# A change to a kernel

A Trainium2 kernel in raw Bass. Each change is traced through the code before it is run; then its result is given, and at the end why.

## The inputs

From the reference program:

~~~python
kernel_name = 'mk_perceiver_d1_seqx_r2_0fbcc1'
~~~

The reference program's inputs, by name, type and shape:

~~~text
x: float32 [1, 256, 512]
ctx_1024: float32 [1, 25088, 512]
L0_xattn_Wk: float32 [512, 512]
L0_xattn_Wv: float32 [512, 512]
L0_xattn_bv: float32 [512]
L0_xattn_Wq: float32 [512, 512]
L0_xattn_bq: float32 [512]
L0_xattn_Wo: float32 [512, 512]
L0_xattn_bo: float32 [512]
L0_attn_W1: float32 [512, 512]
L0_attn_W2: float32 [512, 512]
L0_attn_bias: float32 [512]
L0_attn_embeddings_table: float32 [21, 512]
L0_ffn_router_w: float32 [8, 512]
L0_ffn_expert_bias: float32 [8]
L0_ffn_w1: float32 [8, 1024, 512]
L0_ffn_w3: float32 [8, 1024, 512]
L0_ffn_w2: float32 [8, 512, 1024]
L0_ffn_sw1: float32 [2, 1024, 512]
L0_ffn_sw3: float32 [2, 1024, 512]
L0_ffn_sw2: float32 [2, 512, 1024]
~~~

## The kernel

This version passes the check below. Parts that the changes do not touch are left out, as marked.

~~~python
from contextlib import ExitStack
import math
import concourse.bass as bass
from concourse import mybir
P = 128
F32 = mybir.dt.float32
F16 = mybir.dt.float16
U32 = mybir.dt.uint32
ALU = mybir.AluOpType
ACT = mybir.ActivationFunctionType
AX = mybir.AxisListType
D = 512
DC = D // P
TOK = 256
TB = TOK // P
# ... lines 16 to 21 left out
FIRST = 9
TAPS = 21
SPLIT_TAP = 5
PE_TAPS = [(3, j) for j in range(1, TAPS)] + [(2, j) for j in range(SPLIT_TAP, TAPS)]
PAIRED = 18
LATER = range(PAIRED, TAPS)
# ... lines 28 to 31 left out
NE = 8
NS = 2
NX = NS + NE
ND = NS + 2
NC = NX - ND
CAPS = [2 * ((2 * TOK // (r + 1) + 1) // 2) for r in range(NE - NC, NE)]
WIDE = max(CAPS)
OFFS = [sum(CAPS[:r]) for r in range(NC + 1)]
HID = 1024
HB = HID // P
HH = HID // 2
PIECE = 2048
PIECES = 3 * 4096 // PIECE
RING = 2 * PIECES + 2
SEQ = [0, 1, 9, 2, 8, 3, 7, 4, 6, 5]
# ... lines 47 to 53 stand in the diff
          6: {0: [(7, 2)], 2: [(7, 3)], 7: [(7, 4)]},
          7: {0: [(7, 5)], 2: [(8, 0)], 3: [(8, 1)], 4: [(8, 2)], 5: [(8, 3)], 6: [(8, 4)], 7: [(8, 5)]},
          8: {0: [(9, 0)], 2: [(9, 1)], 4: [(9, 2)], 5: [(9, 3)], 7: [(9, 4)]},
          9: {4: [(9, 5)]}}
SC = 1.0 / math.sqrt(D)
LN_P = 12 * math.log(2.0)
WSC = 64.0
EPS = 1e-5
def need(eng, sem, count):
    if not (isinstance(count, int) and count <= 0):
        eng.wait_ge(sem, count)
def perceiver_kernel(nc, x, ctx_nat, ctx_t, wmats, bq, bv, bo, bias, table, router, ebias, wexp, out):
    with ExitStack() as keep:
        def sb(name, shape, dt, stack=keep):
            return stack.enter_context(nc.sbuf_tensor(name, shape, dt))
        def sem(name):
            return keep.enter_context(nc.semaphore(name))
        ident = sb("ident", [P, P], F32)
        mid_rows = ExitStack()
        x1 = sb("x1", [P, TB, D], F32, mid_rows)
        bo_b = sb("bo_b", [P, D], F32, mid_rows)
        bias_b = sb("bias_b", [P, D], F32, mid_rows)
# ... lines 76 to 78 left out
        ebias_b = sb("ebias_b", [P, NE], F32)
        bq_sb = sb("bq_sb", [P, DC], F32)
        bv_sb = sb("bv_sb", [P, DC], F32)
        table_sb = sb("table_sb", [P, DC, TAPS], F32)
        router_sb = sb("router_sb", [P, DC, NE], F32)
# ... lines 84 to 98 left out
        ones16 = sb("ones16", [P, P], F16)
# ... lines 100 to 108 left out
        comb = sb("comb", [P, TB, NX], F32)
# ... lines 110 to 122 left out
        placeT = sb("placeT", [P, NC + 1, TOK], F16)
# ... lines 124 to 127 left out
        yh = sb("yh", [P, 2, D], F16)
        yl = sb("yl", [P, 2, D], F16)
# ... lines 130 to 145 left out
        land = sb("land", [P, DC // 2, D], F32, att)
# ... lines 147 to 156 left out
        xpad = sb("xpad", [P, DC, TAPS - 1 + TOK], F32, memory)
        memory.close()
        wraw4 = sb("wraw4", [P, PIECE], F32)
        memory_end = sb("memory_end", [P, DC * (TAPS - 1 + 2 * TOK) - PIECE], F32)
        t2 = sb("t2", [P, DC, TOK], F32)
        macc = sb("macc", [P, TB, D], F32)
        xTh = sb("xTh", [P, DC, TOK], F16)
        xTl = sb("xTl", [P, DC, TOK], F16)
        mid = ExitStack()
        t1h = sb("t1h", [P, DC, TOK], F16, mid)
        t1l = sb("t1l", [P, DC, TOK], F16, mid)
        xph = sb("xph", [P, DC, TAPS - 1 + TOK], F16, mid)
        xpl = sb("xpl", [P, DC, TAPS - 1 + TOK], F16, mid)
        mid.close()
        sil = sb("sil", [P, 2, TOK], F32)
        hf = sb("hf", [P, 4, TOK], F32)
        hh = sb("hh", [P, 4, TOK], F16)
        hl = sb("hl", [P, 4, TOK], F16)
        mid_end = sb("mid_end", [P, 2 * (TAPS - 1) * DC // 2], F32)
        wl = sb("wl", [P, 2, PIECES, PIECE], F16)
        xn = prob[:, :, 0:D]
        x_sb = rawN[:, 1, 4:6, :]
# ... lines 179 to 185 stand in the diff
        def cols(bank):
            return ps[:, bank:bank + 2, :].rearrange("p a (b t) -> p (a b) t", t=TOK)
        def square(m):
            parts = wts[:, m].rearrange("p c n -> p (c n)").bitcast(F16).rearrange("p (s c n) -> p s c n", s=2, n=D)
            return parts[:, 0], parts[:, 1]
        landing = [wraw[:, k] for k in range(4)] + [wraw4[:], wraw5[:]]
        tokens = [TOK if col < ND else CAPS[col - ND] for col in SEQ]
        gathers = [e for e in range(NX) if SEQ[e] >= ND]
        turn_of = {e: k for k, e in enumerate(gathers)}
        def spans(e):
            return [(q * P, min(tokens[e], q * P + P)) for q in range((tokens[e] + P - 1) // P)]
        def slab(n):
            n %= RING
            if n < 2 * PIECES:
                return wh[:, n // PIECES, n % PIECES], wl[:, n // PIECES, n % PIECES]
# ... lines 201 to 206 stand in the diff
            return [t[:, (c % 2) * HID + b * P:(c % 2) * HID + (b + 1) * P] for t in slab(PIECES * e + 2 * m + c // 2)]
        def w2(e, b):
            return [t[:, (b % 4) * D:(b % 4 + 1) * D] for t in slab(PIECES * e + 4 + b // 4)]
        s_x = [sem(f"s_x{b}") for b in range(TB)]
        s_wq = [sem(f"s_wq{i}") for i in range(2)]
        s_again = sem("s_again")
# ... lines 213 to 218 left out
        s_small = sem("s_small")
# ... lines 220 to 224 left out
        s_xph = sem("s_xph")
        s_xpl = sem("s_xpl")
        s_x3 = sem("s_x3")
# ... lines 228 to 234 stand in the diff
        s_iota = sem("s_iota")
        s_init = sem("s_init")
        s_dve = sem("s_dve")
        s_stats = sem("s_stats")
        s_mean = sem("s_mean")
        s_var = sem("s_var")
        s_std = sem("s_std")
        s_norm = sem("s_norm")
# ... lines 243 to 249 stand in the diff
        s_qh = sem("s_qh")
        s_ql = sem("s_ql")
        s_hiT = sem("s_hiT")
# ... lines 253 to 279 left out
        s_placed = sem("s_placed")
# ... lines 281 to 283 left out
        s_yh = sem("s_yh")
        s_yl = sem("s_yl")
        s_cs = sem("s_cs")
# ... lines 287 to 294 left out
        s_h2 = sem("s_h2")
        s_Y = sem("s_Y")
        s_macc = sem("s_macc")
        s_out = sem("s_out")
        PAIR_TILES = [(0, 2), (2, 4), (4, 6), (6, 7)]
        tok_view = lambda a: a.rearrange("o (b p) d -> p (o b) d", p=P)
        block = keep.enter_context(nc.Block())
        @block.sync
        def _(sp):
            sp.dma_start(x_sb[:, 0], tok_view(x)[:, 0]).then_inc(s_x[0], 16)
            sp.dma_start(wts[:, 0, 0:2], wmats[0][:, 0:2]).then_inc(s_wq[0], 16)
            sp.dma_start(wts[:, 1], wmats[1]).then_inc(s_wk, 16)
            def load_t(g, slot):
                sp.dma_start(rawT[:, slot], ctx_t[g]).then_inc(s_rawT[slot], 16)
            def load_n(g, slot):
                sp.dma_start(rawN[:, slot], ctx_nat[g]).then_inc(s_rawN[slot], 16)
            def split_t(count):
                sp.wait_ge(s_hiT, 4 * count)
                sp.wait_ge(s_loT, 4 * count)
            def split_n(count):
                sp.wait_ge(s_hiN, 4 * count)
                sp.wait_ge(s_loN, 4 * count)
# ... lines 317 to 324 stand in the diff
                need(sp, s_sql, k)
                c = 2 * (k % 2)
                sp.dma_start(land[:], wmats[2 + k // 2][:, c:c + 2]).then_inc(s_land, 16)
            def turn(n, b):
                sp.wait_ge(s_ph, 2 * n + b + 1)
                need(sp, s_PV, 2 * n + b - 1)
                sp.dma_start_transpose(pTh[:, :, b * P:(b + 1) * P], ph[:, b]).then_inc(s_pT[b], 16)
                sp.wait_ge(s_pl, 2 * n + b + 1)
                sp.dma_start_transpose(pTl[:, :, b * P:(b + 1) * P], pl[:, b]).then_inc(s_pT[b], 16)
            def window(n, par, more_t=True, more_n=True, square=None):
# ... lines 335 to 341 left out
                if square is not None:
# ... lines 343 to 346 left out
            sp.wait_ge(s_qh, 2)
            sp.wait_ge(s_ql, 2)
            load_n(1, 1)
            turn(0, 0)
            for n in range(1, NG):
                if n == FIRST:
                    sp.dma_start(x1[:], tok_view(x)).then_inc(s_again, 16)
                window(n, n % 2, more_t=(n < NG - 2), more_n=(n < NG - 1), square=n - 1 if n < FIRST else None)
            turn(NG - 1, 1)
            def load_piece(expert, k):
                sp.dma_start(landing[k], wexp[expert, :, k * PIECE:(k + 1) * PIECE]).then_inc(s_wraw[k], 16)
# ... lines 358 to 361 left out
            sp.wait_ge(s_xpl, 2)
            sp.wait_ge(s_htl, DC)
            load_piece(0, 4)
            sp.wait_ge(s_norm, 3 * TB)
            load_piece(0, 5)
            for k in range(PIECES):
                sp.wait_ge(s_wlo, k + 1)
                load_piece(1, k)
            sp.wait_ge(s_order, 1)
            for e in range(NS, NX):
                r = SEQ[e] - NS
                routed = sp.value_load(order[0:1, r:r + 1], min_val=0, max_val=NE - 1)
# ... lines 374 to 383 stand in the diff
            pool.wait_ge(s_ident, 1)
            nc.gpsimd.affine_select(out=ident[:], in_=ident[:], compare_op=ALU.not_equal, fill=1.0, base=0,
                                    pattern=[[-1, P]], channel_multiplier=1).then_inc(s_ident, 1)
            nc.gpsimd.iota(iota8[:], pattern=[[1, NE]], base=0, channel_multiplier=0,
                           allow_small_or_imprecise_dtypes=True).then_inc(s_iota, 1)
            nc.gpsimd.memset(comb[:, :, 0:NS], 1.0 / (WSC * WSC)).then_inc(s_iota, 1)
            nc.gpsimd.iota(iota_s[:], pattern=[[1, WIDE]], base=0, channel_multiplier=0,
                           allow_small_or_imprecise_dtypes=True).then_inc(s_iota, 1)
            nc.gpsimd.memset(ones16[:], 1.0).then_inc(s_iota, 1)
            pool.wait_ge(s_iota, 4)
            nc.gpsimd.affine_select(out=before16[:], in_=ones16[:], compare_op=ALU.is_gt, fill=0.0, base=0,
                                    pattern=[[1, P]], channel_multiplier=-1).then_inc(s_iota, 1)
# ... lines 396 to 412 stand in the diff
                    pool.wait_ge(s_diag, 3 * n)
                nc.gpsimd.tensor_scalar(dtap[:], ident[:], table_sb[:, c, j:j + 1], WSC, ALU.mult, ALU.mult)\
                    .then_inc(s_diag, 1)
                pool.wait_ge(s_diag, 3 * n + 1)
# ... lines 417 to 424 stand in the diff
                act.wait_ge(s_var, m + 1)
                nc.scalar.activation(std[:, m % TB:m % TB + 1], var_e[:, m % TB:m % TB + 1], ACT.Sqrt)\
                    .then_inc(s_std, 1)
            def hi_t(g, par, c):
                nc.scalar.activation(cTh[:, par, c], rawT[:, par, c], ACT.Copy).then_inc(s_hiT, 1)
            def hi_n(par, j):
                a, b = PAIR_TILES[j]
                nc.scalar.activation(cNh[:, par, a:b], rawN[:, par, a:b], ACT.Copy).then_inc(s_hiN, 1)
            def landed(sems, g, par):
                act.wait_ge(sems[par], (g - par) * 8 + 16)
            def softmax(n, par, b):
                act.wait_ge(s_ref, 4 * n + 2 * b + 2)
                need(act, s_acc, 2 * n + b - 3)
                nc.scalar.activation(alpha[:, par, b:b + 1], dm[:, par, b:b + 1], ACT.Exp, scale=SC).then_inc(s_alpha, 1)
                scores = psS[:, 2 * b:2 * b + 2, 0:HALF]
                need(act, s_pT[b], 32 * n)
                nc.scalar.activation(ph[:, b].rearrange("p (h k) -> p h k", h=2), scores, ACT.Exp,
                                     bias=nb[:, par, b:b + 1], scale=SC).then_inc(s_ph, 1)
                need(act, s_pl, 2 * n + b - 1)
                nc.scalar.activation(prob[:, b].rearrange("p (h k) -> p h k", h=2), scores, ACT.Exp,
                                     bias=nb[:, par, b:b + 1], scale=SC,
                                     accum_out=rs[:, par, b:b + 1]).then_inc(s_exp, 1)
            act.dma_start(x_sb[:, 1], tok_view(x)[:, 1]).then_inc(s_x[1], 16)
# ... lines 448 to 452 left out
            nc.scalar.activation(xnT[:, 2:4], cols(4)[:, 2:4], ACT.Copy).then_inc(s_eva, 1)
# ... lines 454 to 459 left out
            for h in range(2):
                act.wait_ge(s_pe, 3 + h)
                for c in (2 * h, 2 * h + 1):
                    nc.scalar.activation(qph[:, c], cols(6)[:, c], ACT.Identity, bias=bq_sb[:, c:c + 1]).then_inc(s_qph, 1)
# ... lines 464 to 478 left out
            def square_hi(k):
# ... lines 480 to 483 left out
                nc.scalar.activation(square(k // 2)[0][:, c:c + 2], land[:], ACT.Copy, scale=WSC).then_inc(s_sqh, 1)
            def window(n, par, more_t=True, square=None):
                for b in range(TB):
# ... lines 487 to 492 left out
                    if b == 0:
                        landed(s_rawN, n, par)
                        need(act, s_PV, 2 * n - 2)
# ... lines 496 to 498 left out
                if square is not None:
                    square_hi(square)
            for n in range(1, FIRST):
                window(n, n % 2, square=n - 1)
# ... lines 503 to 510 stand in the diff
                f, j = divmod(n - RING, PIECES)
                if n >= RING:
                    act.wait_ge(s_H if j < 4 else s_h2, HB * f + (4 if j == 4 else HB))
                act.wait_ge(s_wraw[k], 16 * e + 16)
                nc.scalar.activation(slab(n)[0], landing[k], ACT.Copy, scale=WSC).then_inc(s_whi, 1)
            act.wait_ge(s_PV, 2 * NG)
            split_hi(0, 0)
            for h in range(2):
                act.wait_ge(s_pe, 7 + h)
                nc.scalar.activation(t1h[:, 2 * h:2 * h + 2], cols(0)[:, 2 * h:2 * h + 2], ACT.Copy).then_inc(s_eva, 1)
            split_hi(0, 1)
            split_hi(0, 2)
            for c in range(DC):
                act.wait_ge(s_pe, 9 + c // 2)
                nc.scalar.activation(xph[:, c, TAPS - 1:], cols(2)[:, c], ACT.Identity, bias=bv_sb[:, c:c + 1],
                                     scale=1.0 / WSC).then_inc(s_zh, 1)
# ... lines 527 to 530 left out
            nc.scalar.activation(xph[:, 2:4, TAPS - 1:], cols(0)[:, 2:4], ACT.Copy).then_inc(s_xph, 1)
            nc.scalar.activation(xpad[:, 2:4, TAPS - 1:], cols(0)[:, 2:4], ACT.Copy).then_inc(s_x3, 1)
            act.wait_ge(s_ev, 6)
            nc.scalar.activation(xph[:, 0:2, TAPS - 1:], xpad[:, 0:2, TAPS - 1:], ACT.Copy).then_inc(s_xph, 1)
            act.wait_ge(s_pe, 15)
            nc.scalar.activation(t1h[:, 3], ps[:, 6, 0:TOK], ACT.Copy, scale=1.0 / WSC).then_inc(s_hth, 1)
            act.wait_ge(s_zero, SUMMED[0])
            nc.scalar.activation(t1h[:, 0], t1[:, 0], ACT.Copy).then_inc(s_hth, 1)
            act.wait_ge(s_zero, len(DVE_TAPS) + 1)
            nc.scalar.activation(t1h[:, 2], t1[:, 2], ACT.Copy).then_inc(s_hth, 1)
            act.wait_ge(s_zero, len(DVE_TAPS) + 2)
            nc.scalar.activation(t1h[:, 1], t1[:, 1], ACT.Copy).then_inc(s_hth, 1)
            root(4)
            root(5)
            for h in range(2):
                act.wait_ge(s_pe, 19 + h)
                nc.scalar.activation(xTh[:, 2 * h:2 * h + 2], cols(6)[:, 2 * h:2 * h + 2], ACT.Copy).then_inc(s_xh, 1)
# ... lines 548 to 554 left out
            def hidden_hi(i):
# ... lines 556 to 558 left out
                nc.scalar.activation(hh[:, slot, 0:n], hf[:, slot, 0:n], ACT.Copy).then_inc(s_hh, 1)
# ... lines 560 to 573 left out
            def rows_hi(e):
                g = turn_of[e]
                act.wait_ge(s_h2, HB * e + HB)
                need(act, s_cs, TB * g)
                for q, (lo, hi) in enumerate(spans(e)):
                    last = nc.scalar.activation(yh[0:hi - lo, q], ps[0:hi - lo, 4 + q, :], ACT.Copy, scale=1.0 / WSC)
                last.then_inc(s_yh, 1)
            for e in range(NX):
                for b in range(HB):
                    i = HB * e + b
                    silu(i, b % 4, tokens[e])
                    if i > 0:
                        hidden_hi(i - 1)
                    if b == 2 and e - 1 in turn_of:
                        rows_hi(e - 1)
# ... lines 589 to 591 left out
                    if (e, b) == (0, 2):
                        nc.scalar.activation(xnh[:], acc[:], ACT.Copy).then_inc(s_xnh, 1)
                    if e + 1 in turn_of:
                        if b == (7 if e == 1 else 3):
                            gathered_rows(e + 1, 0)
                        elif b == 4 and tokens[e + 1] > P:
                            gathered_rows(e + 1, 1)
                    ahead, at = divmod(i + 1, HB)
                    for f, k in SPLITS.get(ahead, {}).get(at, []):
# ... lines 601 to 607 stand in the diff
            steps = [0]
            def done(ins):
                steps[0] += 1
                ins.then_inc(s_dve, 1)
                dve.wait_ge(s_dve, steps[0])
            def norm(m, src, dst, make):
                made = [0] * TB
                for b in range(TB):
# ... lines 616 to 621 left out
                    if b == 0:
                        need(dve, s_dve, made[0])
# ... lines 624 to 626 left out
                need(dve, s_dve, made[1])
                V.bn_stats(stats[:, 1], src[:, 1]).then_inc(s_stats, 1)
                dve.wait_ge(s_mean, m + 1)
                V.tensor_scalar(var_e[:, 0:1], mv[:, 0, 1:2], EPS, None, ALU.add).then_inc(s_var, 1)
# ... lines 631 to 633 left out
                V.tensor_scalar(var_e[:, 1:2], mv[:, 1, 1:2], EPS, None, ALU.add).then_inc(s_var, 1)
                for b in range(TB):
                    dve.wait_ge(s_std, m + b + 1)
                    done(V.reciprocal(rstd[:, b:b + 1], std[:, b:b + 1]))
                    V.tensor_scalar(dst[:, b], src[:, b], mv[:, b, 0:1], rstd[:, b:b + 1],
                                    ALU.subtract, ALU.mult).then_inc(s_norm, 1)
            def lo_t(g, par, c):
                dve.wait_ge(s_hiT, 4 * g + c + 1)
                V.tensor_tensor(cTl[:, par, c], rawT[:, par, c], cTh[:, par, c], ALU.subtract).then_inc(s_loT, 1)
            def lo_n(g, par, j):
                a, b = PAIR_TILES[j]
                dve.wait_ge(s_hiN, 4 * g + j + 1)
                V.tensor_tensor(cNl[:, par, a:b], rawN[:, par, a:b], cNh[:, par, a:b], ALU.subtract).then_inc(s_loN, 1)
# ... lines 647 to 657 left out
            def prob_lo(n, b):
                dve.wait_ge(s_exp, 2 * n + b + 1)
                V.tensor_tensor(pl[:, b], prob[:, b], ph[:, b], ALU.subtract).then_inc(s_pl, 1)
            def accumulate(n, par, b, final=False):
# ... lines 662 to 664 left out
                V.scalar_tensor_tensor(den[:, b:b + 1], den[:, b:b + 1], alpha[:, par, b:b + 1],
                                       rs[:, par, b:b + 1], ALU.mult, ALU.add).then_inc(s_den, 1)
# ... lines 667 to 671 left out
                V.scalar_tensor_tensor(acc[:, b], acc[:, b], alpha[:, par, b:b + 1], psO[:, b],
                                       ALU.mult, ALU.add).then_inc(s_acc, 1)
                if final:
                    dve.wait_ge(s_acc, h + 1)
                    V.tensor_scalar(acc[:, b], acc[:, b], rden[:, b:b + 1], None, ALU.mult).then_inc(s_ev, 1)
# ... lines 677 to 683 left out
            for h in range(2):
                dve.wait_ge(s_wkh, h + 1)
                V.scalar_tensor_tensor(wkl[:, 2 * h:2 * h + 2], wts[:, 1, 2 * h:2 * h + 2], WSC, wkh[:, 2 * h:2 * h + 2],
                                       ALU.mult, ALU.subtract).then_inc(s_wkl, 1)
# ... lines 688 to 694 left out
            for h in range(2):
                dve.wait_ge(s_qh, h + 1)
                V.scalar_tensor_tensor(qTl[:, 2 * h:2 * h + 2], cols(4)[:, 2 * h:2 * h + 2], 1.0 / WSC,
                                       qTh[:, 2 * h:2 * h + 2], ALU.mult, ALU.subtract).then_inc(s_ql, 1)
# ... lines 699 to 710 left out
            def square_lo(k):
# ... lines 712 to 714 left out
                V.scalar_tensor_tensor(lo[:, c:c + 2].rearrange("p c n -> p (c n)"), land[:].rearrange("p c n -> p (c n)"),
                                       WSC, hi[:, c:c + 2].rearrange("p c n -> p (c n)"), ALU.mult, ALU.subtract)\
                    .then_inc(s_sql, 1)
            def window(n, par, more_t=True, square=None, first=False):
                for b in range(TB):
                    if b == 1:
                        accumulate(n - 1, 1 - par, 0)
                    elif not first:
# ... lines 723 to 730 left out
                if square is not None:
                    square_lo(square)
            for n in range(1, FIRST):
                window(n, n % 2, square=n - 1, first=(n == 1))
# ... lines 735 to 742 stand in the diff
                accumulate(NG - 1, 1, b, final=True)
            def split_lo(e, k, a=0, b=PIECE):
                n = PIECES * e + k
                dve.wait_ge(s_whi, n + 1)
                hi, lo = slab(n)
                last = V.scalar_tensor_tensor(lo[:, a:b], landing[k][:, a:b], WSC, hi[:, a:b], ALU.mult, ALU.subtract)
# ... lines 749 to 751 left out
            V.memset(xpad[:, :, 0:TAPS - 1], 0.0)
            V.memset(xph[:, :, 0:TAPS - 1], 0.0)
            V.memset(xpl[:, :, 0:TAPS - 1], 0.0).then_inc(s_zero, 1)
            for h in range(2):
                dve.wait_ge(s_eva, 2 + h)
                V.tensor_tensor(t1l[:, 2 * h:2 * h + 2], cols(0)[:, 2 * h:2 * h + 2], t1h[:, 2 * h:2 * h + 2],
                                ALU.subtract).then_inc(s_ev, 1)
            for k in range(2):
                split_lo(0, k)
            for c in range(DC):
                dve.wait_ge(s_zh, 2 * (c // 2) + 2)
                V.tensor_scalar(t2[:, c], cols(2)[:, c], 1.0 / WSC, bv_sb[:, c:c + 1], ALU.mult, ALU.add)\
                    .then_inc(s_x3d, 1)
                if c % 2 == 1:
# ... lines 766 to 772 stand in the diff
            norm(TB, x1, acc, attended)
            dve.wait_ge(s_pe, 13)
            V.tensor_copy(xpad[:, 0:2, TAPS - 1:], cols(0)[:, 0:2]).then_inc(s_ev, 1)
# ... lines 776 to 778 left out
            def tap(n):
                c, j = DVE_TAPS[n]
                source = xpad[:, c, TAPS - 1 - j:TAPS - 1 - j + TOK]
                weight = table_sb[:, c, j:j + 1]
                if j == 1:
                    if c == 2:
                        dve.wait_ge(s_x3, 1)
                    last = V.tensor_scalar(t1[:, c], source, weight, None, ALU.mult)
                else:
                    dve.wait_ge(s_zero, tap_done[c])
                    last = V.scalar_tensor_tensor(t1[:, c], source, weight, t1[:, c], ALU.mult, ALU.add)
# ... lines 790 to 803 left out
            for n, h in enumerate((1, 0)):
                dve.wait_ge(s_xph, n + 1)
                dve.wait_ge(s_x3, 1)
                V.tensor_tensor(xpl[:, 2 * h:2 * h + 2, TAPS - 1:], xpad[:, 2 * h:2 * h + 2, TAPS - 1:],
                                xph[:, 2 * h:2 * h + 2, TAPS - 1:], ALU.subtract).then_inc(s_xpl, 1)
# ... lines 809 to 822 left out
            V.scalar_tensor_tensor(t1[:, c], xpad[:, c, TAPS - 1 - j:TAPS - 1 - j + TOK], table_sb[:, c, j:j + 1],
                                   t1[:, c], ALU.mult, ALU.add).then_inc(s_zero, 1)
# ... lines 825 to 832 left out
            for h in range(2):
                dve.wait_ge(s_xh, h + 1)
                V.tensor_tensor(xTl[:, 2 * h:2 * h + 2], cols(6)[:, 2 * h:2 * h + 2], xTh[:, 2 * h:2 * h + 2],
                                ALU.subtract).then_inc(s_xl, 1)
# ... lines 837 to 839 left out
            def route_top():
# ... lines 841 to 847 left out
                V.tensor_tensor(pr[:, :, 0:1], top[:, :, 1:2], top[:, :, 0:1], ALU.subtract).then_inc(s_gap, 1)
# ... lines 849 to 852 left out
            def route_weights():
# ... lines 854 to 857 left out
                dve.wait_ge(s_iota, 2)
# ... lines 859 to 881 left out
            def route_mine():
                V.tensor_scalar(mine16[:], comb[:, :, ND:NX], 0.0, None, ALU.is_gt).then_inc(s_mine, 1)
                V.tensor_scalar(mine[:], comb[:, :, ND:NX], 0.0, None, ALU.is_gt).then_inc(s_mine, 1)
                dve.wait_ge(s_mine, 2)
                done(V.tensor_scalar(comb[:, :, ND:NX], comb[:, :, ND:NX], WSC, None, ALU.mult))
            def route_places():
                dve.wait_ge(s_slot, 1)
                done(V.tensor_copy(slot[:], ps[:, 6, 0:TB * NC].rearrange("p (b r) -> p b r", r=NC)))
                dve.wait_ge(s_iota, 3)
# ... lines 891 to 895 left out
            def route_places_t():
# ... lines 897 to 901 left out
                last.then_inc(s_placed, 1)
            def rows_lo():
                dve.wait_ge(s_xnh, 1)
                V.tensor_tensor(xnl[:], acc[:], xnh[:], ALU.subtract).then_inc(s_xnl, 1)
            routing = {(0, 1): route_top, (0, 2): route_weights, (0, 3): rows_lo, (0, 6): route_order,
# ... lines 907 to 912 left out
            def hidden_lo(i):
                slot, n = i % 4, tokens[i // HB]
                dve.wait_ge(s_hh, i + 1)
                V.tensor_tensor(hl[:, slot, 0:n], hf[:, slot, 0:n], hh[:, slot, 0:n], ALU.subtract).then_inc(s_hl, 1)
            def rows_lo_out(e):
                dve.wait_ge(s_yh, turn_of[e] + 1)
                for q, (lo, hi) in enumerate(spans(e)):
                    last = V.scalar_tensor_tensor(yl[0:hi - lo, q], ps[0:hi - lo, 4 + q, :], 1.0 / WSC,
                                                  yh[0:hi - lo, q], ALU.mult, ALU.subtract)
                last.then_inc(s_yl, 1)
            def combine(e):
                col = SEQ[e]
                for b in range(TB):
                    if e in turn_of:
                        dve.wait_ge(s_cs, TB * turn_of[e] + b + 1)
                        bank = 7 - b
                    elif b == 0:
                        dve.wait_ge(s_Y, e + 1 - sum(f < e for f in gathers))
                        bank = 4
                    else:
                        dve.wait_ge(s_h2, HB * e + HB)
                        bank = 5
                    need(dve, s_macc, TB * e)
                    V.scalar_tensor_tensor(macc[:, b], ps[:, bank, :], comb[:, b, col:col + 1], macc[:, b],
                                           ALU.mult, ALU.add).then_inc(s_macc, 1)
            for e in range(NX):
                for b in range(HB):
                    i = HB * e + b
                    product(i, b % 4, tokens[e])
                    if i > 0:
                        hidden_lo(i - 1)
                    if b == 2 and e > 0:
                        if e - 1 in turn_of:
                            rows_lo_out(e - 1)
                        else:
                            combine(e - 1)
                    if b == 6 and e - 1 in turn_of:
                        combine(e - 1)
                    if (e, b) in routing:
                        routing[e, b]()
# ... lines 953 to 960 stand in the diff
            def transpose_rows(bank, src, sem, count):
                for b in range(TB):
                    pe.wait_ge(sem, count + b + 1)
                    for c in range(DC):
                        last = nc.tensor.transpose(cols(bank)[:, c, b * P:(b + 1) * P], src[:, b, c * P:(c + 1) * P],
# ... lines 966 to 968 left out
            def project_q():
                for o, cs in ((0, (0, 1)), (2, (0, 1)), (0, (2, 3)), (1, range(DC)), (2, (2, 3)), (3, range(DC))):
                    for c in cs:
# ... lines 972 to 974 left out
                        last = mm(cols(6)[:, o], wts[:, 0, c, o * P:(o + 1) * P], xnT[:, c],
# ... lines 976 to 1003 left out
            def scores(n, par, b, first=False):
                for q, k in ((qTh, cTh), (qTh, cTl), (qTl, cTh)):
                    if first and k is cTl:
                        pe.wait_ge(s_loT, 4)
                    for c in range(DC):
                        if first and k is cTh and c % 2 == 0:
                            pe.wait_ge(s_qh if q is qTh else s_ql, c // 2 + 1)
# ... lines 1011 to 1027 left out
            def values(n, par, b):
                pe.wait_ge(s_hiN, 4 * n + 4)
                pe.wait_ge(s_loN, 4 * n + 4)
                need(pe, s_acc, 2 * n + b - 1)
                pe.wait_ge(s_pT[b], 32 * n + 32)
                for t in range(KT):
                    for p, k in ((pTh, cNh), (pTh, cNl), (pTl, cNh)):
                        last = mm(psO[:, b, :], p[:, t, b * P:(b + 1) * P], k[:, par, t],
                                  start=(t == 0 and p is pTh and k is cNh), stop=(t == KT - 1 and p is pTl))
# ... lines 1037 to 1047 left out
                window(2 * i + 1, 1)
                window(2 * i + 2, 0)
            window(NG - 3, 1)
            window(NG - 2, 0)
# ... lines 1052 to 1057 stand in the diff
                mm(out, lhs[0], rhs[1], start=False, stop=False)
                return mm(out, lhs[1], rhs[0], start=False, stop=final)
            pe.wait_ge(s_sql, 8)
            sq = [square(m) for m in range(4)]
            for o in range(DC):
                for w, x16 in ((0, t1h), (1, t1h), (0, t1l)):
                    for c in range(DC):
                        if o == 0 and w == 0 and c % 2 == 0:
                            if x16 is t1h:
# ... lines 1067 to 1069 left out
                        last = mm(cols(2)[:, o], sq[0][w][:, c, o * P:(o + 1) * P], x16[:, c],
                                  start=(c == 0 and w == 0 and x16 is t1h), stop=(c == DC - 1 and x16 is t1l))
                if o % 2 == 1:
                    last.then_inc(s_pe, 1)
            def rows(pair, c, b, pad=0):
# ... lines 1075 to 1103 stand in the diff
                pe.wait_ge(s_xph, n + 1)
                for b in range(TB):
                    for c in cs:
                        for p in range(2):
                            mm(ps[:, 2 + b, :], rows((xph, xpl), c, b, TAPS - 1)[0], of(2, c)[p],
                               start=False, stop=False)
            pe.wait_ge(s_xpl, 2)
            for b in range(TB):
                for c in range(DC):
                    mm(ps[:, 2 + b, :], rows((xph, xpl), c, b, TAPS - 1)[1], of(2, c)[0], start=False, stop=False)
            pe.wait_ge(s_diag, 3 * len(PE_TAPS))
            pe.wait_ge(s_zero, 1)
            for n, (c, j) in enumerate(PE_TAPS):
                final = n + 1 == len(PE_TAPS) or PE_TAPS[n + 1][0] != c
                last = parts(ps[:, {3: 6, 2: 7}[c], 0:TOK], (diagh[:, n], diagl[:, n]),
                             [t[:, c, TAPS - 1 - j:TAPS - 1 - j + TOK] for t in (xph, xpl)],
# ... lines 1120 to 1142 left out
            def lead():
                for m in range(2):
                    pe.wait_ge(s_whi, 2 * m + 2)
                    for b in range(2):
                        for w, xt in ((0, xTh), (0, xTl), (1, xTh)):
                            if b == 0 and w == 1:
                                pe.wait_ge(s_wlo, 2 * m + 2)
                            for c in range(DC):
                                if b == 0 and m == 0 and w == 0 and c % 2 == 0:
                                    pe.wait_ge(s_xh if xt is xTh else s_xl, c // 2 + 1)
# ... lines 1153 to 1156 left out
            def first(e, b):
                i, n = HB * e + b, tokens[e]
                if b == 0:
                    if e in turn_of:
                        pe.wait_ge(s_xgh, turn_of[e] + 1)
                        pe.wait_ge(s_xgl, turn_of[e] + 1)
                need(pe, s_h, i - 3)
                if e in turn_of:
                    xh, xl = [t[:, turn_of[e] % 2] for t in (xgh, xgl)]
                else:
                    xh, xl = xTh, xTl
                for m in range(2):
# ... lines 1169 to 1171 left out
                    for w, xt in ((0, xh), (1, xh), (0, xl)):
                        for c in range(DC):
                            last = mm(ps[:, b % 4, m * TOK:m * TOK + n], w13(e, m, c, b)[w], xt[:, c, 0:n],
                                      start=(c == 0 and w == 0 and xt is xh), stop=(c == DC - 1 and xt is xl))
                last.then_inc(s_H, 1)
            def second(e, b):
                i = HB * e + b
                if b % 4 == 0:
                    pe.wait_ge(s_whi, PIECES * e + 5 + b // 4)
                    pe.wait_ge(s_wlo, PIECES * e + 5 + b // 4)
                if b == 0:
# ... lines 1183 to 1191 stand in the diff
                                  start=(b == 0 and h is hh and w == 0), stop=(b == HB - 1 and h is hl))
                    if b == HB - 1 and q == 0 and e not in turn_of:
                        last.then_inc(s_Y, 1)
                last.then_inc(s_h2, 1)
            def count_rows():
                pe.wait_ge(s_chosen, 1)
                pe.wait_ge(s_iota, 6)
                for b in range(TB):
                    last = mm(ps[:, 6, 0:NE], ones16[:], chosen16[:, b], start=(b == 0), stop=(b == TB - 1))
                last.then_inc(s_load, 1)
            def number_rows():
                pe.wait_ge(s_mine, 1)
                mm(ps[:, 6, 0:NC], before16[:], mine16[:, 0], start=True, stop=True)
                mm(ps[:, 6, NC:2 * NC], ones16[:], mine16[:, 0], start=True, stop=False)
                mm(ps[:, 6, NC:2 * NC], before16[:], mine16[:, 1], start=False, stop=True).then_inc(s_slot, 1)
            def turn_places():
                pe.wait_ge(s_place, 1)
                for e in gathers:
                    r = SEQ[e] - ND
# ... lines 1211 to 1216 left out
            def gather(e, step):
                r, n = SEQ[e] - ND, tokens[e]
                if step == 0:
                    need(pe, s_macc, TB * (e - 2))
                    if turn_of[e] == 0:
                        pe.wait_ge(s_xnl, 1)
                        pe.wait_ge(s_place, 1)
                    else:
                        pe.wait_ge(s_placed, 1)
                else:
                    pe.wait_ge(s_xgh, turn_of[e] + 1)
# ... lines 1228 to 1230 left out
                    parts_of = [(6 + h, (xnh, xnl)[step], (2 * h, 2 * h + 1)) for h in range(2)]
                for bank, rows16, chunks in parts_of:
                    for k, c in enumerate(chunks):
                        for b in range(TB):
# ... lines 1235 to 1241 stand in the diff
                pe.wait_ge(s_placed, 1)
                pe.wait_ge(s_macc, TB * e)
                blocks = list(enumerate(spans(e)))
                for b in range(TB):
                    for t in (yh, yl):
                        for q, (lo, hi) in blocks:
                            last = mm(ps[:, 7 - b, :], placeT[0:hi - lo, r if q == 0 else NC, b * P:(b + 1) * P],
                                      t[0:hi - lo, q], start=(t is yh and q == 0),
                                      stop=(t is yl and q == len(blocks) - 1))
                    last.then_inc(s_cs, 1)
            def expert(e):
                for b in range(3, HB + 3):
                    if b < HB:
                        first(e, b)
                    elif e < NX - 1:
                        first(e + 1, b - HB)
                    if (e, b) in routing:
                        routing[e, b]()
                    if e + 1 in turn_of:
                        if b == (6 if e == 1 else 3):
                            gather(e + 1, 0)
                        elif b == 4 and tokens[e + 1] > P:
                            gather(e + 1, 1)
                    if b == 5 and e - 1 in turn_of:
                        if e + 1 in turn_of:
                            pe.wait_ge(s_xgl, turn_of[e + 1] + 1)
                        scatter(e - 1)
                    second(e, b - 3)
            lead()
            router_logits()
# ... lines 1272 to 1278 stand in the diff
    from concourse.bass_utils import run_bass_kernel_spmd
    a = {name: np.asarray(v) for name, v in inputs.items()}
    def chunks(w):
# ... lines 1282 to 1286 left out
    experts += [(a[f + "w1"][i], a[f + "w3"][i], a[f + "w2"][i]) for i in range(NE)]
    ctx = a["ctx_1024"].reshape(NG, P, KT, DC, P)
    arrays = {
        "x": a["x"],
        "ctx_nat": ctx.reshape(NG, P, KT, D),
# ... lines 1292 to 1295 left out
        "bv": a["L0_xattn_bv"].reshape(DC, P).T,
        "bo": a["L0_xattn_bo"],
        "bias": a["L0_attn_bias"],
        "table": chunks(a["L0_attn_embeddings_table"].T),
# ... lines 1300 to 1312 left out
~~~

## The check

Each version is built for the chip and then run in the instruction-level simulator with its race detector on. The run must end, and the outputs must be finite and agree with the reference within bounds. A version can fail by a data race, a semaphore race, a deadlock, NaN or inf, wrong values, a read of memory that it has not written, or a refusal by the build. The simulator fills memory that was never written with NaN and refuses most reads of bytes that still belong to an earlier tile.

## Change 1, to the kernel above

~~~diff
--- before.py
+++ after.py
@@ -47,7 +47,7 @@
 WIDE_AT = SEQ.index(ND)
 SPLITS = {0: {1: [(0, 5), (1, 0)], 3: [(1, 1)], 4: [(1, 2)], 5: [(1, 3)], 7: [(1, 4)]},
           1: {1: [(1, 5)], 2: [(2, 0)], 3: [(2, 1)], 4: [(2, 2)], 5: [(2, 3)], 6: [(2, 4), (2, 5)], 7: [(3, 0)]},
-          2: {1: [(3, 1)], 3: [(3, 2)], 4: [(3, 3)], 5: [(3, 4)], 7: [(3, 5)]},
+          2: {2: [(3, 1)], 3: [(3, 2)], 4: [(3, 3)], 5: [(3, 4)], 7: [(3, 5)]},
           3: {1: [(4, 0)], 2: [(4, 1)], 3: [(4, 2), (4, 3)], 4: [(4, 4), (4, 5)], 6: [(5, 0)]},
           4: {0: [(5, 1)], 3: [(5, 2)], 4: [(5, 3)], 5: [(5, 4)], 6: [(5, 5)], 7: [(6, 0)]},
           5: {0: [(6, 1)], 2: [(6, 2)], 3: [(6, 3)], 4: [(6, 4)], 5: [(6, 5), (7, 0)], 7: [(7, 1)]},
@@ -179,7 +179,7 @@
         xnT = rawN[:, 1, 0:2, :].rearrange("p a (b t) -> p (a b) t", t=TOK)
         qp16 = rawN[:, 1, 2:4, :].rearrange("p a n -> p (a n)").bitcast(F16).rearrange("p (s c t) -> p s c t", s=2, t=TOK)
         qph, qpl = qp16[:, 0], qp16[:, 1]
-        bias16 = bo_b[:].bitcast(F16)
+        rows16 = land[0:1].rearrange("p a n -> p (a n)").bitcast(F16).rearrange("p (r s n) -> p r s n", s=2, n=D)
         ps = keep.enter_context(nc.psum_tensor("ps", [P, 8, 512], F32))
         psS = ps[:, 0:4, :]
         psO = ps[:, 6:8, :]
@@ -201,6 +201,8 @@
             if n == 2 * PIECES:
                 return spare[:, 0], spare[:, 1]
             return spare[:, 2], t2[:].rearrange("p c t -> p (c t)").bitcast(F16)
+        def last_bank(h, b):
+            return 7 - b if h == 0 else b
         def turned(k):
             return ps[:, 6 + k // 4, (k % 4) * P:(k % 4 + 1) * P].bitcast(F16)
         def w13(e, m, c, b):
@@ -228,7 +230,8 @@
         s_x3d = sem("s_x3d")
         s_hth = sem("s_hth")
         s_htl = sem("s_htl")
-        s_row = sem("s_row")
+        s_rowh = sem("s_rowh")
+        s_rowl = sem("s_rowl")
         s_rawT = [sem(f"s_rawT{i}") for i in range(2)]
         s_rawN = [sem(f"s_rawN{i}") for i in range(2)]
         s_ident = sem("s_ident")
@@ -243,7 +246,6 @@
         s_pe = sem("s_pe")
         s_ev = sem("s_ev")
         s_eva = sem("s_eva")
-        s_res = sem("s_res")
         s_diag = sem("s_diag")
         s_xh = sem("s_xh")
         s_xl = sem("s_xl")
@@ -317,8 +319,8 @@
             load_t(0, 0)
             load_t(1, 1)
             load_n(0, 0)
-            small = [(bv_sb[:], bv), (table_sb[:], table), (router_sb[:], router), (bo_b[:], bo.partition_broadcast(P)),
-                     (bias_b[:], bias.partition_broadcast(P)), (ebias_b[:], ebias.partition_broadcast(P))]
+            small = [(bv_sb[:], bv), (table_sb[:], table), (router_sb[:], router), (bo_b[0:1], bo.partition_broadcast(1)),
+                     (bias_b[0:1], bias.partition_broadcast(1)), (ebias_b[:], ebias.partition_broadcast(P))]
             for dst, src in small:
                 sp.dma_start(dst, src).then_inc(s_small, 16)
             def load_square(k):
@@ -374,10 +376,12 @@
                 for k in range(PIECES):
                     sp.wait_ge(s_wlo, PIECES * e - PIECES + k + 1)
                     load_piece(routed + NS, k)
-            for b in range(TB):
-                sp.wait_ge(s_macc, TB * NX - TB + b + 1)
-                sp.dma_start(tok_view(out)[:, b, :], macc[:, b, :]).then_inc(s_out, 16)
-            sp.wait_ge(s_out, 16 * TB)
+            for h in range(2):
+                for b in range(TB):
+                    sp.wait_ge(s_macc, TB * NX - TB + TB * h + b + 1)
+                    sp.dma_start(tok_view(out)[:, b, h * TOK:(h + 1) * TOK], macc[:, b, h * TOK:(h + 1) * TOK])\
+                        .then_inc(s_out, 16)
+            sp.wait_ge(s_out, 16 * 2 * TB)
         @block.gpsimd
         def _(pool):
             nc.gpsimd.memset(ident[:], 0.0).then_inc(s_ident, 1)
@@ -396,17 +400,6 @@
             pool.wait_ge(s_ident, 2)
             nc.gpsimd.tensor_copy(ident16[:], ident[:]).then_inc(s_iota, 1)
             pool.wait_ge(s_small, 16 * 6)
-            def residual():
-                pool.wait_ge(s_again, 16)
-                for b in range(TB):
-                    nc.gpsimd.tensor_tensor(x1[:, b], x1[:, b], bo_b[:], ALU.add).then_inc(s_res, 1)
-                pool.wait_ge(s_res, TB)
-                nc.gpsimd.tensor_scalar(bias_b[0:1], bias_b[0:1], WSC, None, ALU.mult).then_inc(s_row, 1)
-                pool.wait_ge(s_row, 1)
-                nc.gpsimd.tensor_copy(bias16[0:1, 0:D], bias_b[0:1]).then_inc(s_row, 1)
-                pool.wait_ge(s_row, 2)
-                nc.gpsimd.tensor_tensor(bias16[0:1, D:2 * D], bias_b[0:1], bias16[0:1, 0:D], ALU.subtract)\
-                    .then_inc(s_row, 1)
             for n, (c, j) in enumerate(PE_TAPS):
                 pool.wait_ge(s_S, n + 1)
                 if n > 0:
@@ -417,8 +410,6 @@
                 nc.gpsimd.tensor_copy(diagh[:, n], dtap[:]).then_inc(s_diag, 1)
                 pool.wait_ge(s_diag, 3 * n + 2)
                 nc.gpsimd.tensor_tensor(diagl[:, n], dtap[:], diagh[:, n], ALU.subtract).then_inc(s_diag, 1)
-                if n == 2 * FIRST + 4:
-                    residual()
         @block.scalar
         def _(act):
             def root(m):
@@ -503,8 +494,14 @@
             with act.Fori(FIRST // 2, (NG - 4) // 2) as i:
                 window(2 * i + 1, 1)
                 window(2 * i + 2, 0)
+            def row_hi(r):
+                if r == 0:
+                    act.wait_ge(s_small, 16 * 6)
+                nc.scalar.activation(rows16[:, r, 0], (bo_b, bias_b)[r][0:1], ACT.Copy, scale=WSC).then_inc(s_rowh, 1)
             window(NG - 3, 1)
+            row_hi(0)
             window(NG - 2, 0)
+            row_hi(1)
             window(NG - 1, 1, more_t=False)
             def split_hi(e, k):
                 n = PIECES * e + k
@@ -601,7 +598,12 @@
                         if f > 0:
                             split_hi(f, k)
             hidden_hi(HB * NX - 1)
-            rows_hi(NX - 1)
+            need(act, s_cs, TB * turn_of[NX - 1])
+            for h in range(2):
+                act.wait_ge(s_Y if h == 0 else s_h2, ND + 1 if h == 0 else HB * NX)
+                nc.scalar.activation(yh[0:tokens[NX - 1], 0, h * TOK:(h + 1) * TOK],
+                                     ps[0:tokens[NX - 1], 4 + h, 0:TOK], ACT.Copy, scale=1.0 / WSC)\
+                    .then_inc(s_yh, 1)
         @block.vector
         def _(dve):
             V = nc.vector
@@ -735,8 +737,14 @@
             with dve.Fori(FIRST // 2, (NG - 4) // 2) as i:
                 window(2 * i + 1, 1)
                 window(2 * i + 2, 0)
+            def row_lo(r):
+                dve.wait_ge(s_rowh, r + 1)
+                V.scalar_tensor_tensor(rows16[:, r, 1], (bo_b, bias_b)[r][0:1], WSC, rows16[:, r, 0],
+                                       ALU.mult, ALU.subtract).then_inc(s_rowl, 1)
             window(NG - 3, 1)
+            row_lo(0)
             window(NG - 2, 0)
+            row_lo(1)
             window(NG - 1, 1, more_t=False)
             accumulate(NG - 2, 0, 1)
             for b in range(TB):
@@ -766,7 +774,7 @@
                     dve.wait_ge(s_x3d, c + 1)
                     V.tensor_tensor(xpl[:, c - 1:c + 1, TAPS - 1:], t2[:, c - 1:c + 1], xph[:, c - 1:c + 1, TAPS - 1:],
                                     ALU.subtract).then_inc(s_zl, 1)
-            dve.wait_ge(s_res, TB)
+            dve.wait_ge(s_again, 16)
             def attended(b):
                 dve.wait_ge(s_pe, 11 + b)
                 return V.scalar_tensor_tensor(x1[:, b], ps[:, 4 + b, :], 1.0 / WSC, x1[:, b], ALU.mult, ALU.add)
@@ -953,8 +961,18 @@
                     for f, k in SPLITS[e].get(b, []):
                         split_lo(f, k)
             hidden_lo(HB * NX - 1)
-            rows_lo_out(NX - 1)
-            combine(NX - 1)
+            for h in range(2):
+                n, half = tokens[NX - 1], slice(h * TOK, (h + 1) * TOK)
+                dve.wait_ge(s_yh, turn_of[NX - 1] + 1 + h)
+                V.scalar_tensor_tensor(yl[0:n, 0, half], ps[0:n, 4 + h, 0:TOK], 1.0 / WSC, yh[0:n, 0, half],
+                                       ALU.mult, ALU.subtract).then_inc(s_yl, 1)
+            for h in range(2):
+                half = slice(h * TOK, (h + 1) * TOK)
+                for b in range(TB):
+                    dve.wait_ge(s_cs, TB * (turn_of[NX - 1] + h) + b + 1)
+                    V.scalar_tensor_tensor(macc[:, b, half], ps[:, last_bank(h, b), 0:TOK],
+                                           comb[:, b, SEQ[NX - 1]:SEQ[NX - 1] + 1], macc[:, b, half],
+                                           ALU.mult, ALU.add).then_inc(s_macc, 1)
         @block.tensor
         def _(pe):
             mm = nc.tensor.matmul
@@ -1052,6 +1070,12 @@
             window(NG - 1, 1)
             for b in range(TB):
                 values(NG - 1, 1, b)
+            def row_ones(r, bank):
+                pe.wait_ge(s_rowl, r + 1)
+                for b in range(TB):
+                    for p in range(2):
+                        mm(ps[:, bank + b, :], ones16[0:1], rows16[:, r, p], start=(p == 0), stop=False)
+            row_ones(0, 4)
             transpose_rows(0, acc, s_ev, 1)
             def parts(out, lhs, rhs, first, final):
                 mm(out, lhs[0], rhs[0], start=first, stop=False)
@@ -1075,29 +1099,26 @@
                 return [t[:, c, pad + b * P:pad + (b + 1) * P] for t in pair]
             def of(m, c):
                 return [w[:, c] for w in sq[m]]
-            def hi_rows(bank, b, pair, m, c, pad, first):
+            def hi_rows(bank, b, pair, m, c, pad):
                 for p in range(2):
-                    mm(ps[:, bank, :], rows(pair, c, b, pad)[0], of(m, c)[p], start=(first and p == 0), stop=False)
+                    mm(ps[:, bank, :], rows(pair, c, b, pad)[0], of(m, c)[p], start=False, stop=False)
             def lo_rows(bank, b, pair, m, c, pad, final):
                 return mm(ps[:, bank, :], rows(pair, c, b, pad)[1], of(m, c)[0], start=False, stop=final)
             for c in range(DC):
                 pe.wait_ge(s_zh, c + 1)
-                hi_rows(4, 0, (xph, xpl), 1, c, TAPS - 1, c == 0)
+                hi_rows(4, 0, (xph, xpl), 1, c, TAPS - 1)
             for c in range(2):
-                hi_rows(5, 1, (xph, xpl), 1, c, TAPS - 1, c == 0)
+                hi_rows(5, 1, (xph, xpl), 1, c, TAPS - 1)
             for c in range(DC):
                 pe.wait_ge(s_zl, c // 2 + 1)
                 last = lo_rows(4, 0, (xph, xpl), 1, c, TAPS - 1, c == DC - 1)
             last.then_inc(s_pe, 1)
             for c in range(2, DC):
-                hi_rows(5, 1, (xph, xpl), 1, c, TAPS - 1, False)
+                hi_rows(5, 1, (xph, xpl), 1, c, TAPS - 1)
             for c in range(DC):
                 last = lo_rows(5, 1, (xph, xpl), 1, c, TAPS - 1, c == DC - 1)
             last.then_inc(s_pe, 1)
-            pe.wait_ge(s_row, 3)
-            for b in range(TB):
-                for p in range(2):
-                    mm(ps[:, 2 + b, :], ones16[0:1], bias16[0:1, p * D:(p + 1) * D], start=(p == 0), stop=False)
+            row_ones(1, 2)
             keep_warm(5, 7)
             transpose_rows(0, acc, s_norm, TB)
             for n, cs in enumerate(((2, 3), (0, 1))):
@@ -1183,9 +1204,19 @@
                     if e - 1 in turn_of:
                         pe.wait_ge(s_yl, turn_of[e - 1] + 1)
                     else:
-                        need(pe, s_macc, TB * e)
+                        need(pe, s_macc, TB * e - (tokens[e] <= P))
                 pe.wait_ge(s_hh, i + 1)
                 pe.wait_ge(s_hl, i + 1)
+                if e == NX - 1:
+                    for q in range(2):
+                        for h, w in ((hh, 0), (hh, 1), (hl, 0)):
+                            last = mm(ps[0:tokens[e], 4 + q, 0:TOK], h[:, b % 4, 0:tokens[e]],
+                                      w2(e, b)[w][:, q * TOK:(q + 1) * TOK],
+                                      start=(b == 0 and h is hh and w == 0), stop=(b == HB - 1 and h is hl))
+                        if b == HB - 1 and q == 0:
+                            last.then_inc(s_Y, 1)
+                    last.then_inc(s_h2, 1)
+                    return
                 for q, (lo, hi) in enumerate(spans(e)):
                     for h, w in ((hh, 0), (hh, 1), (hl, 0)):
                         last = mm(ps[0:hi - lo, 4 + q, :], h[:, b % 4, lo:hi], w2(e, b)[w],
@@ -1235,7 +1266,7 @@
                             last = mm(ps[:, bank, k * n:(k + 1) * n], rows16[:, b, c * P:(c + 1) * P],
                                       place[:, b, OFFS[r]:OFFS[r] + n], start=(b == 0), stop=(b == TB - 1))
                 last.then_inc(s_xg, 1)
-            routing = {(0, 4): count_rows, (1, 3): number_rows, (2, 4): turn_places}
+            routing = {(0, 5): count_rows, (1, 3): number_rows, (2, 4): turn_places}
             def scatter(e):
                 r = SEQ[e] - ND
                 pe.wait_ge(s_yl, turn_of[e] + 1)
@@ -1272,7 +1303,16 @@
             first(0, 2)
             for e in range(NX):
                 expert(e)
-            scatter(NX - 1)
+            pe.wait_ge(s_placed, 1)
+            pe.wait_ge(s_macc, TB * (NX - 1))
+            for h in range(2):
+                pe.wait_ge(s_yl, turn_of[NX - 1] + 1 + h)
+                for b in range(TB):
+                    for t in (yh, yl):
+                        last = mm(ps[:, last_bank(h, b), 0:TOK],
+                                  placeT[0:tokens[NX - 1], SEQ[NX - 1] - ND, b * P:(b + 1) * P],
+                                  t[0:tokens[NX - 1], 0, h * TOK:(h + 1) * TOK], start=(t is yh), stop=(t is yl))
+                    last.then_inc(s_cs, 1)
 def kernel(**inputs):
     import numpy as np
     import concourse.bacc as bacc
~~~

### Trace

1. Hunks in order.
- SPLITS[2] moves piece (3,1) from slot 1 to 2.
- `bias16` over `bo_b` goes. `rows16` is an F16 view of `land[0:1]`, shape [1, r=2, s=2, 512].
- `last_bank(h, b)` gives banks 7, 6 for h=0 and 0, 1 for h=1.
- `s_row` and `s_res` go; `s_rowh` and `s_rowl` come.
- `bo_b` and `bias_b` are loaded in partition 0 only.
- The SP store is cut into four halves on `s_macc`.
- Pool loses `residual()`.
- ACT gains `row_hi`, and its last expert evacuates banks 4 and 5 in halves.
- DVE gains `row_lo`, waits on `s_again`, and has a half-wise tail.
- PE gains `row_ones(0, 4)` and `row_ones(1, 2)`. `hi_rows` loses its start flag.
- The `second` wait drops by one for small experts, and expert 9 is cut by columns.
- `count_rows` moves to (0,5), and the final scatter is in halves.

2. SPLITS: (3,1) is n=19, with 19 % 14 = 5, the old piece (0,5). ACT computes `divmod(5, 6)` = (0, 5) and waits `s_h2` ≥ 8, done long before expert 2. The order of pieces stays (3,1), (3,2), (3,3), so the `s_whi` counts still name the right piece. `first(3, 0)` comes in PE's `expert(2)` at b=8, after these. No cycle appears.

3. Row view: `land` holds 2·512 fp32 = 1024 words, hence 2048 F16 = 2·2·512, matching the view. `gather` also binds `rows16`, but as its own loop variable, so it does not disturb the outer name. `row_hi(0)` writes `land` after `window(NG - 3, 1)`. The last square is k=7 at n=8; `square_lo(7)` precedes later DVE windows whose `s_ref` ACT awaits. The DMA fill was awaited through `s_land`. What is later laid over `land` after the attention stack closes depends on sizes in lines left out, so it is not judged.

4. Arithmetic: hi = f16(64·row) and lo = 64·row − hi, with the PSUM sum over p=0,1 giving 64·row. `attended` multiplies by 1/WSC and adds x1, so bo arrives correctly without the Pool addition. `dve.wait_ge(s_again, 16)` replaces the order that `s_res` gave for the x1 DMA. ACT waits `s_small` ≥ 96 before reading the rows, and DVE follows through `s_rowh`. Only partition 0 of `bo_b` and `bias_b` is read in printed code.

5. PSUM starts: `row_ones(0, 4)` starts banks 4 and 5 with p=0, then everything there accumulates with start=False. The Trainium skill's PSUM page says a first matmul clears the `has_written` bits of a whole bank in the quadrants written; b selects separate banks, so neither clears the other's. `row_ones(1, 2)` starts banks 2 and 3. Their readers were `xph` on ACT (`s_zh` ≥ 4) and `t2` on DVE, then `xpl` (`s_zl` ≥ 2), both awaited by PE earlier. That reuse is ordered.

6. Who orders the stationary operand `ones16[0:1]` of `row_ones`? Its writer is Pool: `nc.gpsimd.memset(ones16[:], 1.0).then_inc(s_iota, 1)`, the fourth `s_iota` increment. The old code had `pe.wait_ge(s_row, 3)` before the bias matmuls, and `s_row` was raised by Pool in `residual()`, after `pool.wait_ge(s_iota, 4)`. That wait carried the memset to PE, and it is removed.

7. The new wait is `pe.wait_ge(s_rowl, r + 1)`. Backwards: `s_rowl` comes from DVE, which waits `s_rowh` from ACT, which waits `s_small` from SP's DMAs. No Pool instruction is in that chain. Other Pool signals: `s_ident` reaches 2 before the memset is issued, so a wait on it proves nothing about `ones16`. `s_diag` is raised after it, but PE's printed wait is `3 * len(PE_TAPS)`, after both `row_ones`. `s_iota` is awaited in print by PE only in `count_rows` (≥ 6), and by DVE in `route_weights` (2) and `route_places` (3), all later. `pool.wait_ge(s_S, n + 1)` runs from another engine to Pool, the wrong direction. `s_res`, the other Pool-to-DVE edge, is also gone.

8. So in the printed lines nothing orders the memset before the PE read. In time the memset ends long before the attention loop does, so the value would be 1.0, but the check asks for an order. Lines 976 to 1003 of PE are left out and could hold an earlier `s_iota` wait; that is not assumed.

9. Relaxed wait: tokens are 256, 256, 64, 256, 74, 256, 86, 170, 102, 128. The else branch with a small expert is e=2, 4, 6. For e=2 the wait is `s_macc` ≥ 3: `combine(1)` b=0 has read bank 4. Expert 2 writes only bank 4, while b=1 still reads bank 5. For e=4 it is 7 and for e=6 it is 11, the same shape. Later bank-5 writers e=3, 5, 7 wait `s_yl`, raised by DVE after that combine. Closed by DVE program order and those semaphores.

10. Last expert: e=9 has 128 tokens and turn 5. `second(9, 0)` waits `s_yl` ≥ 5, past the reads of both banks by experts 7 and 8. `s_Y` had 4 dense increments, so ND + 1 = 5 marks bank 4 complete; bank 5 is covered by `s_h2` ≥ 80. ACT waits `s_cs` ≥ 10 (scatter 8 read `yh`/`yl`), then raises `s_yh` to 6 and 7; DVE waits 6 and 7, raises `s_yl` to 6 and 7; PE waits the same.

11. PE waits `s_macc` ≥ 18 before reusing banks 7 and 6. Banks 0 and 1 were read by `silu` and `product` before the `s_hl` counts PE awaited. DVE waits `s_cs` 11, 12, 13, 14, one per half and block. The dropped `need(dve, s_macc, TB * e)` is supplied through PE: `s_cs` ≥ 11 follows PE's wait for 18. SP waits 19, 20, 21, 22 and finally 64 on `s_out`. All agree.

12. `count_rows` at (0,5): DVE raises `s_chosen` during routing around slot 2, and `route_order` is at (0,6). PE reaches b=5 before `first(0, 6)`, so `product(6)` comes after it and no loop forms.

13. Weighing: the halved tail, relaxed wait and moved slots agree with their counts. What remains is `ones16`, whose Pool-to-PE edge went with `s_row`. On the printed lines a data race between that memset and the first `row_ones(0, 4)` matmul is the expected failure. An unseen early wait on `s_iota` would be the way to a pass; the overlay of `land` is a lesser risk of the same kind.

Verdict before the run: it fails with a data race (chance of passing: 38 in 100).

### Result

The version failed with a data race.

~~~text
RaceCondition: Single-core race (core 0)
READ(ones16) without proper synchronization with prior op WRITE(ones16) which is Pool instruction #11, but this READ is only synchronized with Pool instructions through #7.
Prior Instruction I-938 :  PL Memset out=[dt.float16@ones16_set:[[128, 128], [1, 128]]] mode=Const constant=15360  update:S[s_iota]++1
Current Instruction I-4984 :  PE Matmult wait:S[s_rowl]>=1 out=[dt.float32@ps_set+2048:[[4096, 128], [1, 512]]] in=[dt.float16@land_set:[[2048, 1], [1, 512]], dt.float16@ones16_set:[[128, 1], [1, 128]]] start_tensor_calc=True stop_tensor_calc=False tile_size=(32, 128) tile_position=(0, 0) 
~~~

## Trying a fix

Steps 6 and 7 found it: I-938, Pool #11, is the `ones16` memset, and I-4984 is the first `row_ones(0, 4)` matmul, into offset 2048, bank 4. Its `s_rowl` >= 1 carries no Pool edge past #7. The repair needs the memset's fourth `s_iota` increment at PE, once before both calls.

~~~diff
--- before.py
+++ after.py
@@ -1076,4 +1076,5 @@
                     for p in range(2):
                         mm(ps[:, bank + b, :], ones16[0:1], rows16[:, r, p], start=(p == 0), stop=False)
+            pe.wait_ge(s_iota, 4)
             row_ones(0, 4)
             transpose_rows(0, acc, s_ev, 1)
~~~

Count 4 includes the memset, and PE program order covers `row_ones(1, 2)`. Increments 5 and 6 follow Pool's own wait for 4, so they come after the counted ones: no semaphore race. Pool's first four increments wait on nothing from PE, so no cycle appears. The writes to `land` ran before the stop. Remaining risks are its later overlay, which depends on left-out lines, and the unreached halved tail, whose printed counts agree. Chance of passing: 85 in 100.

The patched version passed the check.

The run confirms that the fourth `s_iota` increment closes the race on `ones16`, and that the rest of the change, halved tail included, then passes as a whole; no run tested those hunks alone, and the patched version was not run on a chip. The patch cures the fault with one wait that serves both `row_ones` calls. It gives up no part of the change, and the printed lines show no other place to mend.

## Why change 1 failed

The deciding rule is in the Trainium skill's architecture overview: engines run in parallel and synchronize only through semaphores. Before the change, the wait on `s_row` in PE also covered the constant operand, because Pool raised it after its own wait on the memset. On a chip the memset would likely finish long before attention ends, which is not run; but nothing guarantees it, so harm is unclear.

The trace in hindsight. The forecast was right. Steps 6 and 7 decided it. The result settles the doubt of step 8 over left-out PE lines: no sufficient `s_iota` wait stood there.

Step 7 is false in one phrase, "`s_ident` reaches 2 before the memset is issued". The `affine_select` that raises it is issued earlier, but Pool's `pool.wait_ge(s_ident, 2)` comes after the memset, so the count may arrive later. The conclusion drawn there stands.

Step 12's "around slot 2" for `s_chosen` and step 3's overlay of `land` rest on left-out lines; the patched version, which keeps both, raised no complaint there.

To carry over. When a semaphore wait is removed or replaced, list every operand of the instructions behind it, constants included, and check that each operand's write is still ordered before the read. An edge from the writer's engine counts only if it covers that write: here the read was ordered after Pool instructions through #7, and the memset is #11.
